# Mamba selective scan with attention-modulated gated feed-forward and residual output

A Trainium2 kernel in Tile, and a series of changes to it. Each change is traced through the code, then its result is given.

The first phase normalises `x`, runs 16-head causal attention for each of eight batches, and leaves the transposed activations and a low-rank modulation in the DRAM tiles `scr_x` and `scr_m`. The second phase takes 64 scan steps per batch: `load_scan` brings a `[P, 2, S]` tile through `nc.sync`, Vector or GpSimd scales it, Vector scans it, GpSimd multiplies it, and `sum_states` adds the states of four tiles on the tensor engine into `ps_y`. Between those steps a `queue` of parts interleaves the projections, the convolution and the gated feed-forward, with `prefetch` issuing their weight loads ahead and `later` delaying their follow-up work by a number of half-step chunks. Tile places every semaphore from the written reads and writes, and hands a pool slot on only when the earlier tile's accesses are done.

## The inputs

The reference program's inputs, by name, type and shape:

~~~text
L0_attn_x: float32 [8, 512, 512]
L0_attn_W_in: float32 [2048, 512]
L0_attn_conv_w: float32 [1024, 1, 4]
L0_attn_conv_b: float32 [1024]
L0_attn_W_x: float32 [33, 1024]
L0_attn_A_log: float32 [1024, 16]
L0_attn_dt_bias: float32 [1024]
L0_attn_out_W: float32 [512, 1024]
L0_attn_D: float32 [1024]
L0_ffn_ln1_w: float32 [512]
L0_ffn_ln2_w: float32 [512]
L0_ffn_Wq: float32 [512, 512]
L0_ffn_Wk: float32 [512, 512]
L0_ffn_Wv: float32 [512, 512]
L0_ffn_Wo: float32 [512, 512]
L0_ffn_A: float32 [512, 16]
L0_ffn_B: float32 [16, 2048]
L0_ffn_W_in_base: float32 [2048, 512]
L0_ffn_W_up_base: float32 [2048, 512]
L0_ffn_W_down: float32 [512, 2048]
~~~

## The kernel

This version passes the check below.

~~~python
import math
from contextlib import ExitStack
import concourse.bass as bass
import concourse.tile as tile
from concourse import mybir
from concourse._compat import with_exitstack
from concourse.bass import ts
from concourse.masks import make_identity
F32 = mybir.dt.float32
AF = mybir.ActivationFunctionType
ALU = mybir.AluOpType
AX = mybir.AxisListType
PSUM = bass.MemoryType.PSUM
DRAM = bass.MemoryType.DRAM
P = 128
NB = 8
S = 512
DM = 512
KT = DM // P
TT = S // P
DI = 1024
ND = DI // P
NS = 16
NH = 16
HD = DM // NH
HG = NH * HD // P
NF = 2048 // P
R = 16
LN_EPS = 1e-5
RMS_EPS = 1e-6
MOD_SCALE = 0.1
MASKED = -1e30
QD = 32
@with_exitstack
def mamba_gated_ffn_kernel(
    ctx: ExitStack,
    tc: tile.TileContext,
    x: bass.AP,
    w_in: bass.AP,
    conv_w: bass.AP,
    conv_b: bass.AP,
    w_x: bass.AP,
    a_log: bass.AP,
    dt_bias: bass.AP,
    out_w: bass.AP,
    d_skip: bass.AP,
    ln1_w: bass.AP,
    ln2_w: bass.AP,
    w_q: bass.AP,
    w_k: bass.AP,
    w_v: bass.AP,
    w_o: bass.AP,
    lora_a: bass.AP,
    lora_b: bass.AP,
    w_ffn: bass.AP,
    out: bass.AP,
):
    nc = tc.nc
    const = ctx.enter_context(tc.tile_pool(name="const", bufs=1))
    dram = ctx.enter_context(tc.tile_pool(name="scratch", bufs=1, space=DRAM))
    scr_x = [dram.tile([P, 2 * KT, S], F32, tag=f"scr_x{b}", name=f"scr_x{b}") for b in range(NB)]
    scr_m = [dram.tile([R, S], F32, tag=f"scr_m{b}", name=f"scr_m{b}") for b in range(NB)]
    scr_p = [dram.tile([2 * NS + 1, S], F32, tag=f"scr_p{b}", name=f"scr_p{b}") for b in range(NB)]
    scr_c = [dram.tile([DI, S], F32, tag=f"scr_c{b}", name=f"scr_c{b}") for b in range(NB)]
    scr_a = dram.tile([NS, DI], F32, tag="scr_a", name="scr_a")
    ident = const.tile([P, P], F32, tag="ident", name="ident")
    make_identity(nc, ident)
    stats = const.tile([P, NB, TT, 2], F32, tag="stats", name="stats")
    with ExitStack() as c1:
        wp = c1.enter_context(tc.tile_pool(name="a_w", bufs=1))
        row = c1.enter_context(tc.tile_pool(name="a_row", bufs=8))
        big = c1.enter_context(tc.tile_pool(name="a_big", bufs=2))
        sm = c1.enter_context(tc.tile_pool(name="a_small", bufs=4))
        pp = c1.enter_context(tc.tile_pool(name="a_p", bufs=8))
        ps_s = c1.enter_context(tc.tile_pool(name="a_ps_s", bufs=2, space=PSUM))
        ps_mm = c1.enter_context(tc.tile_pool(name="a_ps_mm", bufs=2, space=PSUM))
        ps_o = c1.enter_context(tc.tile_pool(name="a_ps_o", bufs=1, space=PSUM))
        xts = {}
        def load_x(b):
            xts[b] = []
            for tt in range(TT):
                xt = row.tile([P, DM], F32, tag="xt", name=f"xt_{b}_{tt}")
                nc.sync.dma_start(xt, x[b, ts(tt, P), :])
                xts[b].append(xt)
        load_x(0)
        ln1 = wp.tile([P, KT], F32, tag="ln1", name="ln1")
        nc.gpsimd.dma_start(ln1, ln1_w)
        ln2 = wp.tile([P, KT], F32, tag="ln2", name="ln2")
        nc.gpsimd.dma_start(ln2, ln2_w)
        a_sb = wp.tile([P, KT, R], F32, tag="a_sb", name="a_sb")
        nc.gpsimd.dma_start(a_sb, lora_a)
        wq = wp.tile([P, HG, KT, P], F32, tag="wq", name="wq")
        wk = wp.tile([P, HG, KT, P], F32, tag="wk", name="wk")
        wv = wp.tile([P, KT, DM], F32, tag="wv", name="wv")
        wo = wp.tile([P, KT, DM], F32, tag="wo", name="wo")
        nc.sync.dma_start(wv, w_v)
        nc.sync.dma_start(wq, w_q)
        nc.sync.dma_start(wk, w_k)
        nc.sync.dma_start(wo, w_o)
        eps_ln = wp.tile([P, 1], F32, tag="eps_ln", name="eps_ln")
        nc.vector.memset(eps_ln, LN_EPS)
        eps_rms = wp.tile([P, 1], F32, tag="eps_rms", name="eps_rms")
        nc.vector.memset(eps_rms, RMS_EPS)
        mask = wp.tile([P, P], F32, tag="mask", name="mask")
        nc.gpsimd.memset(mask, 0.0)
        nc.gpsimd.affine_select(
            out=mask, in_=mask, pattern=[[-1, P]], compare_op=ALU.is_ge,
            fill=MASKED, base=0, channel_multiplier=1,
        )
        woa = wp.tile([P, HG, R], F32, tag="woa", name="woa")
        for hg in range(HG):
            ps = ps_mm.tile([P, 512], F32, tag="mm", name=f"ps_woa_{hg}")
            for jt in range(KT):
                nc.tensor.matmul(
                    ps[:, :R], lhsT=wo[:, jt, ts(hg, P)], rhs=a_sb[:, jt, :],
                    start=(jt == 0), stop=(jt == KT - 1),
                )
            nc.vector.tensor_copy(woa[:, hg, :], ps[:, :R])
        scale = 1.0 / math.sqrt(HD)
        xhT, x1 = {}, {}
        norm, vals, qks, mods, outs = {}, {}, {}, {}, {}
        def normalise(b):
            xt = xts.pop(b)
            mv = sm.tile([P, TT, 2], F32, tag="mv", name=f"mv_{b}")
            for tt in range(TT):
                st = sm.tile([P, nc.vector.BN_STATS_DIM], F32, tag="bn", name=f"bn_{b}_{tt}")
                nc.vector.bn_stats(out=st, in_=xt[tt])
                nc.vector.bn_aggr(out=mv[:, tt, :], in_=st)
            sd = sm.tile([P, TT], F32, tag="sd", name=f"sd_{b}")
            nc.scalar.activation(sd, mv[:, :, 1], AF.Sqrt, bias=eps_ln)
            nc.vector.tensor_copy(stats[:, b, :, 0], mv[:, :, 0])
            nc.vector.reciprocal(stats[:, b, :, 1], sd)
            rstd = stats[:, b, :, 1]
            v2 = sm.tile([P, TT], F32, tag="v2", name=f"v2_{b}")
            nc.vector.tensor_tensor(v2, mv[:, :, 1], rstd, ALU.mult)
            nc.vector.tensor_tensor(v2, v2, rstd, ALU.mult)
            sd2 = sm.tile([P, TT], F32, tag="sd2", name=f"sd2_{b}")
            nc.scalar.activation(sd2, v2, AF.Sqrt, bias=eps_rms)
            rs2 = sm.tile([P, TT], F32, tag="rs2", name=f"rs2_{b}")
            nc.vector.reciprocal(rs2, sd2)
            norm[b] = []
            for tt in range(TT):
                n = row.tile([P, DM], F32, tag="xn", name=f"xn_{b}_{tt}", bufs=5)
                nc.vector.tensor_scalar(
                    n, xt[tt], stats[:, b, tt, 0:1], stats[:, b, tt, 1:2],
                    ALU.subtract, ALU.mult,
                )
                h = row.tile([P, DM], F32, tag="xh", name=f"xh_{b}_{tt}", bufs=5)
                nc.scalar.activation(h, n, AF.Copy, scale=rs2[:, tt : tt + 1])
                norm[b].append((n, h))
            xhT[b] = big.tile([P, 2 * KT, S], F32, tag="xnhT", name=f"xnhT_{b}")
            x1[b] = big.tile([P, KT, S], F32, tag="x1T", name=f"x1T_{b}")
            vals[b] = big.tile([P, TT, DM], F32, tag="v_sb", name=f"v_{b}")
        def turn(b, kt):
            ps = ps_mm.tile([P, 512], F32, tag="mm", name=f"ps_xn_{b}_{kt}")
            for tt in range(TT):
                nc.tensor.transpose(ps[:, ts(tt, P)], norm[b][tt][0][:, ts(kt, P)], ident)
            nc.vector.tensor_copy(xhT[b][:, kt, :], ps)
            ps = ps_mm.tile([P, 512], F32, tag="mm", name=f"ps_xh_{b}_{kt}")
            for tt in range(TT):
                nc.tensor.transpose(ps[:, ts(tt, P)], norm[b][tt][1][:, ts(kt, P)], ident)
            nc.scalar.activation(x1[b][:, kt, :], ps, AF.Copy, scale=ln1[:, kt : kt + 1])
            nc.vector.tensor_scalar(
                xhT[b][:, KT + kt, :], ps, ln2[:, kt : kt + 1], None, ALU.mult
            )
            if kt == KT - 1:
                nc.gpsimd.dma_start(scr_x[b], xhT[b])
        def values(b, tt):
            ps = ps_mm.tile([P, 512], F32, tag="mm", name=f"ps_v_{b}_{tt}")
            for kt in range(KT):
                nc.tensor.matmul(
                    ps, lhsT=x1[b][:, kt, ts(tt, P)], rhs=wv[:, kt, :],
                    start=(kt == 0), stop=(kt == KT - 1),
                )
            nc.scalar.copy(vals[b][:, tt, :], ps)
        def query_key(b, hg, w, nm):
            ps = ps_mm.tile([P, 512], F32, tag="mm", name=f"ps_{nm}_{b}_{hg}")
            for kt in range(KT):
                nc.tensor.matmul(
                    ps, lhsT=w[:, hg, kt, :], rhs=x1[b][:, kt, :],
                    start=(kt == 0), stop=(kt == KT - 1),
                )
            t = pp.tile([P, S], F32, tag=nm, name=f"{nm}_{b}_{hg}", bufs=2)
            if nm == "q":
                nc.scalar.copy(t, ps)
            else:
                nc.vector.tensor_copy(t, ps)
            qks[b, hg, nm] = t
        def probabilities(b, hg, qt, i):
            qT, kT = qks[b, hg, "q"], qks[b, hg, "k"]
            w = (qt + 1) * P
            at = f"{b}_{hg}_{qt}_{i}"
            sc = ps_s.tile([P, 2, 512], F32, tag="s", name=f"s_{at}")
            for n in range(2):
                h = 2 * i + n
                nc.tensor.matmul(
                    sc[:, n, :w], lhsT=qT[ts(h, HD), ts(qt, P)], rhs=kT[ts(h, HD), :w],
                    start=True, stop=True,
                )
            nc.vector.tensor_tensor(
                sc[:, :, qt * P : w], sc[:, :, qt * P : w],
                mask.unsqueeze(1).to_broadcast([P, 2, P]), ALU.add,
            )
            mx = sm.tile([P, 2], F32, tag="mx", name=f"mx_{at}")
            nc.vector.reduce_max(mx, sc[:, :, :w], axis=AX.X)
            nc.vector.tensor_scalar(mx, mx, -scale, None, ALU.mult)
            den = sm.tile([P, 2], F32, tag="den", name=f"den_{at}")
            pr = pp.tile([P, 2, S], F32, tag="p", name=f"p_{at}", bufs=4)
            for n in range(2):
                nc.scalar.activation(
                    pr[:, n, :w], sc[:, n, :w], AF.Exp, bias=mx[:, n : n + 1],
                    scale=scale, accum_out=den[:, n : n + 1],
                )
            nc.vector.reciprocal(den, den)
            for n in range(2):
                nc.vector.tensor_scalar(
                    pr[:, n, :w], pr[:, n, :w], den[:, n : n + 1], None, ALU.mult
                )
            return pr
        def attend(b, hg, qt, i, pr):
            w = (qt + 1) * P
            at = f"{b}_{hg}_{qt}_{i}"
            if (b, hg) not in outs:
                outs[b, hg] = ps_o.tile([P, S], F32, tag="o", name=f"o_ps_{b}_{hg}")
            o_ps = outs[b, hg]
            pts = []
            for n in range(2):
                ps = ps_mm.tile([P, 512], F32, tag="mm", name=f"ps_pt_{at}_{n}")
                for kt in range(qt + 1):
                    nc.tensor.transpose(ps[:, ts(kt, P)], pr[:, n, ts(kt, P)], ident)
                pt = pp.tile([P, S], F32, tag="pt", name=f"pt_{at}_{n}", bufs=6)
                if n == 0:
                    nc.scalar.copy(pt[:, :w], ps[:, :w])
                else:
                    nc.vector.tensor_copy(pt[:, :w], ps[:, :w])
                pts.append(pt)
            for kt in range(qt + 1):
                for n in range(2):
                    h = 2 * i + n
                    nc.tensor.matmul(
                        o_ps[ts(h, HD), ts(qt, P)],
                        lhsT=vals[b][:, kt, hg * P + h * HD : hg * P + (h + 1) * HD],
                        rhs=pts[n][:, ts(kt, P)],
                        start=(kt == 0), stop=(kt == qt),
                    )
            if (qt, i) != (TT - 1, 1):
                return
            if hg == 0:
                mods[b] = ps_o.tile([R, S], F32, tag="mod", name=f"mod_ps_{b}")
            o_sb = pp.tile([P, S], F32, tag="o_sb", name=f"o_{b}_{hg}", bufs=2)
            nc.scalar.copy(o_sb, o_ps)
            nc.tensor.matmul(
                mods[b], lhsT=woa[:, hg, :], rhs=o_sb, start=(hg == 0), stop=(hg == HG - 1)
            )
            if hg == HG - 1:
                modulation(b)
        def modulation(b):
            ha = ps_mm.tile([P, 512], F32, tag="mm", name=f"ps_ha_{b}")
            for kt in range(KT):
                nc.tensor.matmul(
                    ha[:R, :], lhsT=a_sb[:, kt, :], rhs=xhT[b][:, KT + kt, :],
                    start=(kt == 0), stop=(kt == KT - 1),
                )
            th = pp.tile([R, S], F32, tag="mod_t", name=f"mod_t_{b}", bufs=2)
            nc.scalar.activation(th, mods[b], AF.Tanh)
            nc.vector.scalar_tensor_tensor(th, th, MOD_SCALE, ha[:R, :], ALU.mult, ALU.mult)
            nc.gpsimd.dma_start(scr_m[b], th)
        def prepare(b):
            return (
                [lambda: normalise(b)]
                + [lambda kt=kt: turn(b, kt) for kt in range(KT)]
                + [lambda tt=tt: values(b, tt) for tt in range(TT)]
            )
        def project(b, hg):
            query_key(b, hg, wq, "q")
            query_key(b, hg, wk, "k")
        for part in prepare(0):
            part()
        project(0, 0)
        last = None
        for b in range(NB):
            if b + 1 < NB:
                load_x(b + 1)
                parts = prepare(b + 1)
            else:
                parts = []
            for hg in range(HG):
                for qt in range(TT):
                    for i in range(2):
                        pr = probabilities(b, hg, qt, i)
                        if last is not None:
                            attend(*last)
                        last = (b, hg, qt, i, pr)
                        if hg > 0 and parts:
                            parts.pop(0)()
                        if (qt, i) == (2, 0):
                            if hg + 1 < HG:
                                project(b, hg + 1)
                            elif b + 1 < NB:
                                project(b + 1, 0)
        attend(*last)
    wp = ctx.enter_context(tc.tile_pool(name="w", bufs=1))
    wst = ctx.enter_context(tc.tile_pool(name="wst", bufs=2))
    act = ctx.enter_context(tc.tile_pool(name="act", bufs=2))
    xcp = ctx.enter_context(tc.tile_pool(name="xcp", bufs=2 * ND))
    mp = ctx.enter_context(tc.tile_pool(name="mp", bufs=NF))
    scan = ctx.enter_context(tc.tile_pool(name="scan", bufs=9))
    tmp = ctx.enter_context(tc.tile_pool(name="tmp", bufs=2))
    ps_mm = ctx.enter_context(tc.tile_pool(name="ps_mm", bufs=4, space=PSUM))
    ps_y = ctx.enter_context(tc.tile_pool(name="ps_y", bufs=1, space=PSUM))
    ps_a = ctx.enter_context(tc.tile_pool(name="ps_a", bufs=1, space=PSUM))
    def const_tile(shape, name, src):
        t = wp.tile(shape, F32, tag=name, name=name)
        nc.sync.dma_start(t, src)
        return t
    xnt, ht = {}, {}
    def load_xn(b):
        xnt[b] = act.tile([P, KT, S], F32, tag="xnt", name=f"xnt_{b}")
        nc.sync.dma_start(xnt[b], scr_x[b][:, :KT, :])
    def load_h(b):
        ht[b] = act.tile([P, KT, S], F32, tag="ht", name=f"ht_{b}", bufs=1)
        nc.sync.dma_start(ht[b], scr_x[b][:, KT:, :])
        modh[b] = act.tile([2 * QD, S], F32, tag="modh", name=f"modh_{b}", bufs=1)
        for i in range(2):
            nc.sync.dma_start(modh[b][i * QD : i * QD + R, :], scr_m[b])
    xc, gates, mlp, modh, spread, ys = {}, {}, {}, {}, {}, {}
    load_xn(0)
    cw = const_tile([P, ND, 4], "cw", conv_w)
    cb = const_tile([P, ND], "cb", conv_b)
    dsk = const_tile([P, ND], "dsk", d_skip)
    al = scan.tile([P, ND, NS], F32, tag="x", name="al")
    nc.sync.dma_start(al, a_log)
    alt = scan.tile([NS, ND, P], F32, tag="x", name="alt")
    for h in range(2):
        ps = ps_mm.tile([P, 512], F32, tag="mm", name=f"ps_al_{h}")
        for d in range(4):
            nc.tensor.transpose(ps[:NS, ts(d, P)], al[:, 4 * h + d, :], ident)
        nc.vector.tensor_copy(
            alt[:, 4 * h : 4 * h + 4, :], ps[:NS, :].rearrange("n (d p) -> n d p", d=4)
        )
    nc.sync.dma_start(scr_a, alt.rearrange("n d p -> n (d p)"))
    an = wp.tile([P, ND * 4, 4], F32, tag="an", name="an")
    for n in range(NS):
        nc.sync.dma_start(
            an[n * 8 : n * 8 + 8], scr_a[n].rearrange("(g c i) -> c g i", c=8, i=4)
        )
    dtb = const_tile([P, ND], "dtb", dt_bias)
    wx = const_tile([P, ND, 2 * NS + 1], "wx", w_x)
    lob = wp.tile([2 * QD, NF // 2, P], F32, tag="lob", name="lob")
    for i in range(2):
        nc.sync.dma_start(
            lob[i * QD : i * QD + R], lora_b.rearrange("r (f i c) -> i r f c", i=2, c=P)[i]
        )
    nc.vector.tensor_scalar(cw, cw, 0.5, None, ALU.mult)
    nc.vector.tensor_scalar(cb, cb, 0.5, None, ALU.mult)
    nc.scalar.activation(an, an, AF.Exp)
    nc.vector.tensor_scalar(an, an, -1.0, None, ALU.mult)
    ones = wp.tile([P, P], F32, tag="ones", name="ones")
    nc.vector.memset(ones, 1.0)
    dts = wp.tile([P, 1], F32, tag="dts", name="dts")
    nc.vector.reduce_sum(dts, dtb, axis=AX.X)
    ps = ps_mm.tile([P, 512], F32, tag="mm", name="ps_dtb")
    nc.tensor.matmul(ps[:, 0:1], lhsT=ones, rhs=dts, start=True, stop=True)
    mb = wp.tile([P, 1], F32, tag="mb", name="mb")
    nc.vector.tensor_scalar(mb, ps[:, 0:1], 1.0 / DI, None, ALU.mult)
    sel = wp.tile([P, 4, QD], F32, tag="sel", name="sel")
    for i in range(4):
        w = scan.tile([P, NS, QD], F32, tag="x", name=f"sel_{i}")
        nc.gpsimd.memset(w, 0.0)
        nc.gpsimd.affine_select(
            out=w, in_=w, pattern=[[-QD, NS], [-1, QD]], compare_op=ALU.not_equal,
            fill=1.0, base=i, channel_multiplier=4,
        )
        nc.vector.reduce_sum(sel[:, i, :], w.rearrange("p n m -> p m n"), axis=AX.X)
    decay = ps_a.tile([P, 2, S], F32, tag="decay", name="decay")
    nc.vector.memset(decay[:, :, 0:1], 0.0)
    dtb_ps = ps_a.tile([P, S], F32, tag="dtb_ps", name="dtb_ps")
    def in_proj(b, c):
        w = loaded.pop(("win", b, c))
        ps = ps_mm.tile([P, 512], F32, tag="mm", name=f"ps_in_{b}_{c}")
        for kt in range(KT):
            nc.tensor.matmul(
                ps, lhsT=w[:, kt, :], rhs=xnt[b][:, kt, :], start=(kt == 0), stop=(kt == KT - 1)
            )
        return ps
    loaded = {}
    def load_win(b, c):
        w = wst.tile([P, KT, P], F32, tag="win", name=f"win_{b}_{c}", bufs=3)
        nc.sync.dma_start(w, w_in[c])
        loaded["win", b, c] = w
    def load_gu(b, f):
        w = wst.tile([P, 2, KT, P], F32, tag="wgu", name=f"wgu_{b}_{f}", bufs=3)
        nc.sync.dma_start(w, w_ffn[f][:, :2])
        loaded["wgu", b, f] = w
    def load_down(b, m, q):
        w = wst.tile([P, NF // 4, P], F32, tag="wd", name=f"wd_{b}_{m}_{q}", bufs=5)
        nc.sync.dma_start(w, w_ffn[ts(q, NF // 4), :, 2, m, :].rearrange("f p c -> p f c"))
        loaded["wd", b, m, q] = w
    def load_out(b, m):
        w = wst.tile([P, ND, P], F32, tag="wout", name=f"wout_{b}_{m}", bufs=2)
        nc.sync.dma_start(w, out_w[:, :, ts(m, P)])
        loaded["wout", b, m] = w
    def conv_in(b, d):
        st = {}
        def taps():
            ps = st["ps"]
            acc = st["acc"]
            for k in (2, 1, 0):
                sh = 3 - k
                nc.vector.scalar_tensor_tensor(
                    acc[:, sh:], ps[:, : S - sh], cw[:, d, k : k + 1], acc[:, sh:],
                    ALU.mult, ALU.add,
                )
            nc.scalar.activation(ps, acc, AF.Tanh)
        def silu():
            t = xcp.tile([P, S], F32, tag="xc", name=f"xc_{b}_{d}")
            nc.vector.scalar_tensor_tensor(t, st["ps"], 1.0, st["acc"], ALU.add, ALU.mult)
            xc[b, d] = t
        def store():
            nc.sync.dma_start(scr_c[b][ts(d, P), :], xc[b, d])
        def run():
            ps = in_proj(b, d)
            acc = tmp.tile([P, S], F32, tag="conv", name=f"conv_{b}_{d}")
            nc.scalar.activation(acc, ps, AF.Identity, bias=cb[:, d : d + 1], scale=cw[:, d, 3:4])
            st.update(ps=ps, acc=acc)
            return [(1, taps), (2, silu), (4, store)]
        return [(4, [("win", lambda: load_win(b, d))], run)]
    def z_gate(b, d):
        st = {}
        def gate():
            t = tmp.tile([P, S], F32, tag="z", name=f"z_{b}_{d}")
            nc.vector.scalar_tensor_tensor(t, st["th"], 1.0, st["ps"], ALU.add, ALU.mult)
            gates[b, d] = t
        def run():
            ps = in_proj(b, ND + d)
            th = tmp.tile([P, S], F32, tag="th", name=f"zth_{b}_{d}", bufs=3)
            nc.scalar.activation(th, ps, AF.Tanh, scale=0.5)
            st.update(ps=ps, th=th)
            return [(1, gate)]
        return [(4, [("win", lambda: load_win(b, ND + d))], run)]
    def gate_up(b, fp):
        st = {}
        def product(i, which):
            w = loaded["wgu", b, 2 * fp + i]
            ps = ps_mm.tile([P, 512], F32, tag="mm", name=f"ps_gu_{b}_{fp}_{i}_{which}")
            for kt in range(KT):
                nc.tensor.matmul(
                    ps, lhsT=w[:, which, kt, :], rhs=ht[b][:, kt, :],
                    start=(kt == 0), stop=(which == 1 and kt == KT - 1),
                )
            st[i, which] = ps
            return []
        def modulated():
            for i in range(2):
                nc.tensor.matmul(
                    st[i, 0], lhsT=lob[i * QD : i * QD + R, fp, :],
                    rhs=modh[b][i * QD : i * QD + R, :], start=False, stop=True,
                )
            for i in range(2):
                th = tmp.tile([P, S], F32, tag="th", name=f"gth_{b}_{fp}_{i}", bufs=3)
                nc.scalar.activation(th, st[i, 0], AF.Tanh, scale=0.5)
                st["th", i] = th
            return [(1, lambda: gate(0)), (1, lambda: gate(1))]
        def gate(i):
            m = mp.tile([P, S], F32, tag="m", name=f"m_{b}_{2 * fp + i}")
            nc.vector.scalar_tensor_tensor(m, st["th", i], 1.0, st[i, 0], ALU.add, ALU.mult)
            mlp[b, 2 * fp + i] = m
        def up(i):
            m = mlp[b, 2 * fp + i]
            nc.vector.scalar_tensor_tensor(m, m, 0.5, st[i, 1], ALU.mult, ALU.mult)
        def second(i):
            product(i, 1)
            loaded.pop(("wgu", b, 2 * fp + i))
            return [(2, lambda: up(i))]
        return [
            (4, [("wgu", lambda: load_gu(b, 2 * fp))], lambda: product(0, 0)),
            (4, [("wgu", lambda: load_gu(b, 2 * fp + 1))], lambda: product(1, 0)),
            (1, [], modulated),
            (4, [], lambda: second(0)),
            (4, [], lambda: second(1)),
        ]
    def finish(b, m):
        st = {}
        def down(q):
            if q == 0:
                st["acc"] = ps_mm.tile([P, 512], F32, tag="mm", name=f"ps_acc_{b}_{m}")
            w = loaded.pop(("wd", b, m, q))
            for j in range(NF // 4):
                f = q * (NF // 4) + j
                nc.tensor.matmul(
                    st["acc"], lhsT=w[:, j, :], rhs=mlp[b, f], start=(f == 0), stop=(f == NF - 1)
                )
            return [(1, residual)] if q == 3 else []
        def residual():
            f = tmp.tile([P, S], F32, tag="f", name=f"f_{b}_{m}")
            nc.vector.tensor_tensor(f, st["acc"], xnt[b][:, m, :], ALU.add)
            nc.scalar.activation(st["acc"], f, AF.Tanh, scale=0.5)
            st["f"] = f
        def out_proj(q):
            if q == 0:
                st["ps"] = ps_mm.tile([P, 512], F32, tag="mm", name=f"ps_out_{b}_{m}")
            w = loaded["wout", b, m]
            for d in range(4 * q, 4 * q + 4):
                nc.tensor.matmul(
                    st["ps"], lhsT=w[:, d, :], rhs=xc[b, d], start=(d == 0), stop=(d == ND - 1)
                )
            if q == 1:
                loaded.pop(("wout", b, m))
                return [(1, product), (3, turn), (5, add), (7, store)]
            return []
        def product():
            f = st["f"]
            nc.vector.scalar_tensor_tensor(f, st["acc"], 1.0, f, ALU.add, ALU.mult)
            nc.vector.scalar_tensor_tensor(f, f, 0.5, st["ps"], ALU.mult, ALU.mult)
            xt = tmp.tile([P, TT, P], F32, tag="xt", name=f"fx_{b}_{m}")
            nc.sync.dma_start(xt, x[b, :, ts(m, P)].rearrange("(t p) c -> p t c", p=P))
            st["xt"] = xt
        def turn():
            ps = ps_mm.tile([P, 512], F32, tag="mm", name=f"ps_turn_{b}_{m}")
            for tt in range(TT):
                nc.tensor.transpose(ps[:, ts(tt, P)], st["f"][:, ts(tt, P)], ident)
            st["pt"] = ps
        def add():
            xt = st["xt"]
            nc.vector.tensor_tensor(
                xt, st["pt"].rearrange("p (t c) -> p t c", t=TT), xt, ALU.add
            )
        def store():
            nc.sync.dma_start(out[b, :, ts(m, P)].rearrange("(t p) c -> p t c", p=P), st["xt"])
        return [
            (4, [("wd", lambda q=q: load_down(b, m, q))], lambda q=q: down(q)) for q in range(4)
        ] + [
            (4, [("wout", lambda: load_out(b, m))], lambda: out_proj(0)),
            (5, [], lambda: out_proj(1)),
        ]
    def step_size(b):
        st = {}
        W = 2 * NS + 1
        def project(tt):
            if tt == 0:
                st["ps"] = ps_mm.tile([P, 512], F32, tag="mm", name=f"ps_p_{b}")
            for d in range(ND):
                nc.tensor.matmul(
                    st["ps"][:, tt * W : (tt + 1) * W], lhsT=xc[b, d][:, ts(tt, P)],
                    rhs=wx[:, d, :], start=(d == 0), stop=(d == ND - 1),
                )
            return [(1, softplus)] if tt == TT - 1 else []
        def softplus():
            ps = st["ps"][:, : TT * W].rearrange("p (t w) -> p t w", t=TT)
            s = tmp.tile([P, 5, TT], F32, tag="sp", name=f"sp_{b}")
            v, ee, ww, ln, dd = (s[:, i, :] for i in range(5))
            p = tmp.tile([P, TT, W], F32, tag="p", name=f"p_{b}")
            nc.vector.tensor_scalar(v, ps[:, :, W - 1], mb, None, ALU.add)
            nc.scalar.activation(ww, v, AF.Abs)
            nc.scalar.activation(ee, ww, AF.Exp, scale=-1.0)
            nc.vector.tensor_scalar(ww, ee, 1.0, None, ALU.add)
            nc.scalar.activation(ln, ww, AF.Ln)
            nc.vector.tensor_scalar(dd, ww, 1.0, None, ALU.subtract)
            nc.vector.tensor_scalar(ww, dd, 0.0, None, ALU.is_equal)
            nc.vector.tensor_tensor(ln, ln, ww, ALU.add)
            nc.vector.tensor_tensor(dd, dd, ww, ALU.add)
            nc.vector.reciprocal(dd, dd)
            nc.vector.tensor_tensor(ln, ln, dd, ALU.mult)
            nc.vector.tensor_tensor(ln, ln, ee, ALU.mult)
            nc.vector.scalar_tensor_tensor(p[:, :, W - 1], v, 0.0, ln, ALU.max, ALU.add)
            nc.vector.tensor_tensor(
                p[:, :, :NS], ps[:, :, :NS],
                p[:, :, W - 1 : W].to_broadcast([P, TT, NS]), ALU.mult,
            )
            nc.vector.tensor_copy(p[:, :, NS : 2 * NS], ps[:, :, NS : 2 * NS])
            st["p"] = p
        def turn():
            ps = ps_mm.tile([P, 512], F32, tag="mm", name=f"ps_pt_{b}")
            for tt in range(TT):
                nc.tensor.transpose(ps[:W, ts(tt, P)], st["p"][:, tt, :], ident)
            pt = tmp.tile([W, S], F32, tag="pt", name=f"pt_{b}", bufs=1)
            nc.scalar.copy(pt, ps[:W, :])
            nc.sync.dma_start(scr_p[b], pt)
            sb = act.tile([P, S], F32, tag="bb", name=f"bb_{b}")
            nc.sync.dma_start(sb, rows(b, 0))
            sc = act.tile([P, S], F32, tag="cc", name=f"cc_{b}")
            nc.sync.dma_start(sc, rows(b, NS))
            sd = act.tile([P, S], F32, tag="dt", name=f"dt_{b}")
            nc.sync.dma_start(sd, scr_p[b][2 * NS, :].partition_broadcast(P))
            spread[b] = (sb, sc, sd)
            return []
        parts = [(2, [], lambda tt=tt: project(tt)) for tt in range(TT)]
        return parts, [(1, [], turn)]
    def rows(b, at):
        r = scr_p[b][at : at + NS, :]
        return r.unsqueeze(1).to_broadcast([NS, P // NS, S])
    STEPS = ND * 8
    TOTAL = NB * STEPS
    xs = {}
    def place(k):
        b, r = divmod(k, STEPS)
        cbk, r = divmod(r, 8)
        ip, j = divmod(r, 4)
        return b, cbk, j, 2 * ip
    def load_scan(k):
        if k >= TOTAL:
            return
        b, cbk, j, i0 = place(k)
        t = scan.tile([P, 2, S], F32, tag="x", name=f"x_{k}")
        r = scr_c[b][cbk * P + j * QD : cbk * P + (j + 1) * QD, :]
        r = r.rearrange("(c i) t -> c (i t)", i=4)[:, i0 * S : (i0 + 2) * S]
        nc.sync.dma_start(t, r.partition_broadcast(NS))
        xs[k] = t
    def decays(k):
        if k >= TOTAL:
            return
        b, cbk, j, i0 = place(k)
        for n in range(2):
            g = cbk * NS + j * 4 + i0 + n
            nc.scalar.activation(
                decay[:, n, 1:], spread[b][2][:, 1:], AF.Exp, scale=an[:, g // 4, g % 4 : g % 4 + 1]
            )
    def inputs(k):
        if k >= TOTAL:
            return
        b = place(k)[0]
        t = xs[k]
        if k % 2 == 0:
            if k % STEPS == 0:
                nc.scalar.copy(dtb_ps, spread[b][0])
            nc.vector.tensor_tensor(t, t, dtb_ps.unsqueeze(1).to_broadcast([P, 2, S]), ALU.mult)
        else:
            nc.gpsimd.tensor_tensor(
                t, t, spread[b][0].unsqueeze(1).to_broadcast([P, 2, S]), ALU.mult
            )
    def scan_step(k):
        t = xs[k].rearrange("p i t -> p (i t)")
        nc.vector.tensor_tensor_scan(
            t, decay.rearrange("p i t -> p (i t)"), t, 0.0, ALU.mult, ALU.add
        )
    def outputs(k):
        b = place(k)[0]
        t = xs[k]
        nc.gpsimd.tensor_tensor(
            t, t, spread[b][1].unsqueeze(1).to_broadcast([P, 2, S]), ALU.mult
        )
    def sum_states(k):
        b, cbk, _, i0 = place(k)
        if i0 == 0:
            ys[b, cbk] = ps_y.tile([P, S], F32, tag="y", name=f"y_{b}_{cbk}")
        y = ys[b, cbk]
        for n in range(2):
            for j in range(4):
                nc.tensor.matmul(
                    y[ts(j, QD), :], lhsT=sel[:, i0 + n, :], rhs=xs[k - 3 + j][:, n, :],
                    start=(i0 + n == 0), stop=(i0 + n == 3),
                )
        for j in range(4):
            xs.pop(k - 3 + j)
        return [(1, lambda: finish_y(b, cbk))] if i0 == 2 else []
    def finish_y(b, d):
        t, y = xc[b, d], ys.pop((b, d))
        nc.vector.scalar_tensor_tensor(y, t, dsk[:, d : d + 1], y, ALU.mult, ALU.add)
        nc.vector.scalar_tensor_tensor(t, y, 0.5, gates.pop((b, d)), ALU.mult, ALU.mult)
    def batch_parts(b):
        first = []
        if b > 0:
            for m in range(KT):
                first += finish(b - 1, m)
        pairs = [gate_up(b, fp) for fp in range(NF // 2)]
        convs, sizes = [], ([], [])
        if b + 1 < NB:
            convs = [conv_in(b + 1, d) for d in range(ND)]
            sizes = step_size(b + 1)
        rest = list(pairs[0])
        if b + 1 < NB:
            rest.insert(0, (0, [("xn", lambda: load_xn(b + 1))], lambda: []))
        for i in range(1, NF // 2):
            for _ in range(2 if i in (2, 4, 5) else 1):
                if convs:
                    rest += convs.pop(0)
            rest += pairs[i]
            if b + 1 < NB and i == NF // 2 - 3:
                rest += sizes[0]
            if b + 1 < NB and i == NF // 2 - 2:
                rest += sizes[1]
        if b + 1 < NB:
            rest.append((0, [("h", lambda: load_h(b + 1))], lambda: []))
        parts = first + rest
        total = sum(p[0] for p in parts) + 4 * ND
        done, out_, z = 0, [], 0
        for p in parts:
            while z < ND and done >= total * (8 * z) / STEPS:
                out_ += z_gate(b, z)
                done += 4
                z += 1
            out_.append(p)
            done += p[0]
        while z < ND:
            out_ += z_gate(b, z)
            z += 1
        return out_
    queue = []
    limits = {"win": 3, "wgu": 3, "wd": 5, "wout": 2, "xn": 1, "h": 1}
    held = {}
    state = {"load": 0, "run": 0, "chunk": 0}
    later = {}
    def prefetch():
        while state["load"] < min(len(queue), state["run"] + 8):
            for kind, fn in queue[state["load"]][1]:
                if kind == "xn" or kind == "h":
                    if state["load"] > state["run"]:
                        return
                elif sum(held.values()) >= 0 and held.get(kind, 0) >= limits[kind] - 1:
                    return
                held[kind] = held.get(kind, 0) + 1
                fn()
            state["load"] += 1
    def run_part():
        prefetch()
        units, loads, fn = queue[state["run"]]
        state["run"] += 1
        for kind, _ in loads:
            held[kind] -= 1
        for delay, f in fn() or []:
            later.setdefault(state["chunk"] + delay, []).append(f)
        prefetch()
        return units
    def next_chunk():
        state["chunk"] += 1
        for f in later.pop(state["chunk"], []):
            f()
    def flush():
        while later:
            next_chunk()
    for d in range(ND):
        queue.extend(conv_in(0, d))
    sizes = step_size(0)
    while state["run"] < len(queue):
        run_part()
        next_chunk()
    load_h(0)
    flush()
    queue.extend(sizes[0])
    while state["run"] < len(queue):
        run_part()
    flush()
    queue.extend(sizes[1])
    run_part()
    for k in range(6):
        load_scan(k)
    inputs(0)
    inputs(1)
    decays(0)
    bursts = {}
    for b in range(NB):
        n0 = len(queue)
        queue.extend(batch_parts(b))
        total = sum(p[0] for p in queue[n0:])
        done = 0
        for s in range(STEPS):
            k = b * STEPS + s
            for c in range(2):
                next_chunk()
                if c == 0 and k in bursts:
                    for delay, f in sum_states(bursts.pop(k)):
                        later.setdefault(state["chunk"] + delay, []).append(f)
                while state["run"] < len(queue) and done < total * (2 * s + c + 1) / (2 * STEPS):
                    done += run_part()
                if c == 0:
                    load_scan(k + 6)
                    scan_step(k)
                    decays(k + 1)
                    outputs(k)
                    if k % 4 == 3:
                        bursts[k + 2] = k
            inputs(k + 2)
    while bursts:
        k = min(bursts)
        next_chunk()
        for delay, f in sum_states(bursts.pop(k)):
            later.setdefault(state["chunk"] + delay, []).append(f)
        next_chunk()
    flush()
    for m in range(KT):
        queue.extend(finish(NB - 1, m))
    while state["run"] < len(queue):
        run_part()
        next_chunk()
    flush()
def _laid_out(inputs):
    import numpy as np
    a = {k: np.asarray(v) for k, v in inputs.items()}
    def chunks(w):
        return w.reshape(-1, P, w.shape[1] // P, P).transpose(0, 3, 2, 1)
    def inner(w):
        w = w.reshape(w.shape[0] // P, P, *w.shape[1:])
        return w.transpose(1, 0, *range(2, w.ndim))
    down = a["L0_ffn_W_down"].T.reshape(NF, P, 1, KT, P)
    gate = chunks(a["L0_ffn_W_in_base"])[:, :, None]
    up = chunks(a["L0_ffn_W_up_base"])[:, :, None]
    laid = {
        "x": a["L0_attn_x"],
        "w_in": chunks(a["L0_attn_W_in"]),
        "conv_w": inner(a["L0_attn_conv_w"][:, 0, :]),
        "conv_b": inner(a["L0_attn_conv_b"]),
        "w_x": inner(a["L0_attn_W_x"].T),
        "a_log": inner(a["L0_attn_A_log"]),
        "dt_bias": inner(a["L0_attn_dt_bias"]),
        "out_w": inner(a["L0_attn_out_W"].T),
        "d_skip": inner(a["L0_attn_D"]),
        "ln1_w": inner(a["L0_ffn_ln1_w"]),
        "ln2_w": inner(a["L0_ffn_ln2_w"]),
        "w_q": chunks(a["L0_ffn_Wq"]).transpose(1, 0, 2, 3),
        "w_k": chunks(a["L0_ffn_Wk"]).transpose(1, 0, 2, 3),
        "w_v": inner(a["L0_ffn_Wv"].T),
        "w_o": inner(a["L0_ffn_Wo"]),
        "lora_a": inner(a["L0_ffn_A"]),
        "lora_b": a["L0_ffn_B"],
        "w_ffn": np.concatenate([gate, up, down], axis=2),
    }
    return {k: np.ascontiguousarray(v) for k, v in laid.items()}
def kernel(**inputs):
    import concourse.bacc as bacc
    from concourse.bass_utils import run_bass_kernel_spmd
    nc = bacc.Bacc("TRN2", target_bir_lowering=False, num_devices=1)
    arrays, args = {}, []
    for name, a in _laid_out(inputs).items():
        arrays[f"in_{name}"] = a
        args.append(
            nc.dram_tensor(f"in_{name}", a.shape, mybir.dt.from_np(a.dtype), kind="ExternalInput").ap()
        )
    out = nc.dram_tensor("out_0", (NB, S, DM), F32, kind="ExternalOutput").ap()
    with tile.TileContext(nc) as tc:
        mamba_gated_ffn_kernel(tc, *args, out)
    r = run_bass_kernel_spmd(nc, [arrays], core_ids=[0])
    return r.results[0]["out_0"]
~~~

## The check

Each version is built for the chip and then run in the instruction-level simulator with its race detector on. The run must end, and the outputs must be finite and agree with the reference within bounds. A version can fail by a data race (a PSUM bank conflict among them), a semaphore race, a deadlock, NaN or inf, wrong values, a read of memory that it has not written, or a refusal by the build. The simulator fills memory that was never written with NaN and refuses most reads of bytes that still belong to an earlier tile. Tile gives a tile its slot at its first write; tiles of one tag take their slots in the order in which the code first writes them, while other ready work may be reordered; a deadlock over slots is found when the kernel is built.

## Change 1, to the kernel above

~~~diff
--- before.py
+++ after.py
@@ -757,7 +757,7 @@
             k = b * STEPS + s
             for c in range(2):
                 next_chunk()
-                if c == 0 and k in bursts:
+                if c == 1 and k in bursts:
                     for delay, f in sum_states(bursts.pop(k)):
                         later.setdefault(state["chunk"] + delay, []).append(f)
                 while state["run"] < len(queue) and done < total * (2 * s + c + 1) / (2 * STEPS):
~~~

The change issues each `sum_states` burst in the second half of its step, after that step's `load_scan`, `scan_step` and `outputs`, instead of in the first half. Two things are to be checked: whether nine `scan` slots still let every `load_scan` obtain a slot with no circular wait, and whether each `finish_y` is still written before `out_proj` reads its `xc` tile and before `ps_y` is reused.

`scan` has nine slots for tag `x`. For `k % 4 == 3`, `bursts[k + 2] = k` puts the burst that frees tiles k-3 to k into step k+2. At step k, `load_scan(k + 6)` meets tiles k-3 to k+5 in all nine slots, so it and the loads of steps k+1 and k+2, all written ahead of the burst, wait for it. Ahead of the burst, `scan_step` has reached tile k+2 and `inputs` tile k+3, all within the nine. Nothing the burst needs touches a waiting tile, and other ready work, weight loads included, may pass one. The four freed slots serve the loads of steps k to k+3.

`finish_y`, one chunk after a burst with `i0 == 2`, opens step k+3; the next burst, at k+6, is the first that can take the single `ps_y` slot. For a batch's last block, `finish_y` opens `s = 2` of the next batch. There 20 units precede `out_proj(0)`, at 309/128 (268/128 in the last batch) per half step, so `out_proj(0)` is written at `s = 4`. After the loop, `while bursts:` writes `finish_y` before the final `finish` parts are queued.

Verdict: it passes the check.

Result: the version passed the check.

## Change 2, on top of change 1

~~~diff
--- before.py
+++ after.py
@@ -309,6 +309,7 @@
     ps_mm = ctx.enter_context(tc.tile_pool(name="ps_mm", bufs=4, space=PSUM))
     ps_y = ctx.enter_context(tc.tile_pool(name="ps_y", bufs=1, space=PSUM))
     ps_a = ctx.enter_context(tc.tile_pool(name="ps_a", bufs=1, space=PSUM))
+    ctx.enter_context(tc.manual_schedule())
     def const_tile(shape, name, src):
         t = wp.tile(shape, F32, tag=name, name=name)
         nc.sync.dma_start(t, src)
~~~

The change enters `tc.manual_schedule()` for the second phase, where `sum_states` is already issued in the second half of its step. Two things are to be checked: whether every weight load that the parts ahead of a `sum_states` need can issue without waiting behind a blocked `load_scan`, and whether each `mm` tile in `ps_mm` gets one of four slots without depending on later-written work.

Under `tc.manual_schedule()` each engine keeps the written order. The Trainium skill's page "DMA: Bandwidth & Descriptors" says a DMA's semaphore wait is held on the issuing sequencer, so a `load_scan` without a slot stops every later `nc.sync` load. At `s = 63` of batch 0, tiles k-3 to k+5 fill the nine `scan` slots: four await the `sum_states` of step k+2, five are loaded ahead. `load_scan(k + 6)` therefore waits for that burst.

`prefetch` stops at `len(queue)`, and batch 1's parts enter by `queue.extend(batch_parts(b))` after this step. Its first weight load, `load_win(1, ND)` for `z_gate(1, 0)`, thus stands behind the blocked load. `in_proj` on `nc.tensor`, written at step k+1, waits for that weight. `sum_states`, on `nc.tensor` at step k+2, waits behind `in_proj`, and no other work frees an `x` slot. The circle is closed.

The four `ps_mm` slots last went to `gate_up(0, 7)`. The oldest is freed by Vector's `gate(0)`, written in batch 0 from tiles already filled, so `mm` adds no wait. The kernel deadlocks over `scan`.

Verdict: it deadlocks.

Result: the version deadlocked.

~~~text
DeadlockException: Deadlock detected!
Tile x_69_11031 (needed by I-11032, InstDMACopy from kernel.py::608) is waiting for a slot of tag 'x' of pool 'scan' (bufs=9); all of that tag's slots are held by x_60_10867, x_61_10889, x_62_10904, x_63_10918, x_64_10950, x_65_10962, x_66_10974, x_67_10987, x_68_11012.
If the tiles on a line above must be live at the same time, raise bufs= for their tag or give some of them another tag.
  line 830, in kernel: with tile.TileContext(nc) as tc:
~~~

## Change 3, to the kernel above

~~~diff
--- before.py
+++ after.py
@@ -304,7 +304,7 @@
     act = ctx.enter_context(tc.tile_pool(name="act", bufs=2))
     xcp = ctx.enter_context(tc.tile_pool(name="xcp", bufs=2 * ND))
     mp = ctx.enter_context(tc.tile_pool(name="mp", bufs=NF))
-    scan = ctx.enter_context(tc.tile_pool(name="scan", bufs=9))
+    scan = ctx.enter_context(tc.tile_pool(name="scan", bufs=10))
     tmp = ctx.enter_context(tc.tile_pool(name="tmp", bufs=2))
     ps_mm = ctx.enter_context(tc.tile_pool(name="ps_mm", bufs=4, space=PSUM))
     ps_y = ctx.enter_context(tc.tile_pool(name="ps_y", bufs=1, space=PSUM))
~~~

The change raises the `scan` pool from nine buffers to ten and leaves the schedule and the `load_scan` lookahead unchanged. Two things are to be checked: whether all SBUF pools open in the second phase still fit in a partition with one more slot of that size, and whether each reused `scan` slot is rewritten by `load_scan` only after `sum_states` has read its earlier tile.

The first-phase pools close with `c1`. Per partition, with tiles rounded up to 32 bytes, `const` holds 0.75 KiB, `w` 6.8125, `wst` 6 + 12 + 10 + 8 = 36, `act` 16 + 8 + 2 + 4 + 4 + 4 = 38, and `xcp` and `mp` 16 × 2 = 32 each. The largest tile of tag `x` is `[P, 2, S]` in F32, 4 KiB, so `bufs=10` takes 40 KiB. That makes 185.5625 KiB before `tmp`, the last SBUF pool entered.

`tmp` needs 4 KiB each for `conv`, `z`, `f` and `xt`, 6 for `th`, 2 for `pt` and 1.25 for `sp` and `p`, bringing the sum to 210.8125 KiB. The Trainium skill's page "SBUF — State Buffer" gives 224 KiB active less 16 KiB of descriptor scratch, about 208 KiB usable. Nine slots sum to 206.8125 KiB; the tenth leaves `tmp` without room.

Reuse of a slot is sound: the matmuls of `sum_states` are the last readers of an `xs` tile, and the slot passes to a later `load_scan` only after them. The build refuses the kernel before that order matters.

Verdict: the build refuses it.

Result: the version was refused by the build.

~~~text
ValueError: Not enough space for pool "tmp" with 25.25 kb per partition, max_allocated=0 in MemoryType.SB. There was 22.28125 kb per partition left
  Pool allocated at kernel.py:308
  line 830, in kernel: mamba_gated_ffn_kernel(tc, *args, out)
~~~
